# A change to a kernel

A Trainium2 kernel in raw Bass. Each change is traced through the code before it is run; then its result is given, and at the end why.

## The inputs

From the reference program:

~~~python
kernel_name = 'mk_early_fusion_d1_tok_img1024_r4_9262cf'
~~~

The reference program's inputs, by name, type and shape:

~~~text
x: float32 [32, 3, 96, 96]
txt: float32 [32, 77, 256]
L0_tok_ln1_g: float32 [768]
L0_tok_ln1_b: float32 [768]
L0_tok_W_proj: float32 [768, 256]
L0_tok_b_proj: float32 [256]
L0_tok_ln2_g: float32 [256]
L0_tok_ln2_b: float32 [256]
L0_tok_cls_token: float32 [1, 1, 256]
L0_tok_pos_emb: float32 [1, 37, 256]
L0_attn_ln_gamma: float32 [256]
L0_attn_ln_beta: float32 [256]
L0_attn_w_qkv: float32 [256, 3072]
L0_attn_w_out: float32 [1024, 256]
L0_ffn_gate_w: float32 [16, 256]
L0_ffn_gate_b: float32 [16]
L0_ffn_We1: float32 [16, 256, 128]
L0_ffn_be1: float32 [16, 128]
L0_ffn_We2: float32 [16, 128, 256]
L0_ffn_be2: float32 [16, 256]
L0_ffn_We3: float32 [16, 256, 128]
L0_ffn_be3: float32 [16, 128]
L0_ffn_ws1: float32 [256, 256]
L0_ffn_bs1: float32 [256]
L0_ffn_ws2: float32 [256, 256]
L0_ffn_bs2: float32 [256]
L0_ffn_ws3: float32 [256, 256]
L0_ffn_bs3: float32 [256]
~~~

## The kernel

This version passes the check below. Parts that the changes do not touch are left out, as marked.

~~~python
from contextlib import ExitStack
import concourse.bass as bass
# ... lines 3 to 8 stand in the diff
AX = mybir.AxisListType
B, C, IMG, PATCH = 32, 3, 96, 16
SIDE = IMG // PATCH
NP = SIDE * SIDE
TXT = 77
N = NP + 1 + TXT
D = 256
KD = D // 128
HEADS, DH = 16, 64
HALF = DH // 2
QUADS = HEADS // 4
SCALE = DH ** -0.5
E, G4, EPG = 16, 4, 4
INTER = 128
SHC = 2
GB = 4
GROUPS = B // GB
GT = GB * N
HB = B // 2
PR = HB * SIDE
PCH = 2 * C
EPS = 1e-5
# ... lines 31 to 36 stand in the diff
TILES = (B * N * TOPK - E) // TS + E
ONE = D + E
IDS = ONE + 1
# ... lines 40 to 54 left out
        self.sem = ctx.enter_context(nc.semaphore(name))
    def by(self, ins, count=1):
        self.given += count
        ins.then_inc(self.sem, count)
    def at(self, g, n):
        return g * self.per_pass + (n + self.start)
LATE_KEYS = [("rank",), ("cT",), ("y", "b", 0), ("y", "b", 1)]
def pe_bank_schedule():
# ... lines 63 to 90 left out
    for kc in range(KD):
# ... lines 92 to 98 left out
    for kc in range(KD):
# ... lines 100 to 103 left out
        for half in range(2):
# ... lines 105 to 113 left out
    count = per_bank(lambda key: key[0] in ("xT", "qk") or key[0] == "v" and key[1] < 2), per_bank(lambda key: key in LATE_KEYS)
    return turns, uses, *count
def early_fusion_program(nc, a, out, zscr, hrows, xrows, yrows):
    TURN, USES, AHEAD, LATE = pe_bank_schedule()
    ctx = ExitStack()
    with ctx:
        def sb(name, shape, dt=F32):
            return ctx.enter_context(nc.sbuf_tensor(name, shape, dt))
        def sem(name):
            return ctx.enter_context(nc.semaphore(name))
        signals = []
# ... lines 125 to 134 stand in the diff
        ws2 = sb("ws2", [128, SHC, D])
        gwT = sb("gwT", [128, KD, E])
        be2s = sb("be2s", [E + 1, D])
        bs1T = sb("bs1T", [128, SHC])
        bs3T = sb("bs3T", [128, SHC])
        lngT = sb("lngT", [128, KD])
        lnbT = sb("lnbT", [128, KD])
        gateb = sb("gateb", [128, E])
        cosT = sb("cosT", [128, N])
        sinT = sb("sinT", [128, N])
        ident = sb("ident", [128, 128])
        tri = sb("tri", [128, E, E])
        pos = sb("pos", [NP + 1, D])
        counts = sb("counts", [128, COUNTS])
        before = sb("before", [N, N])
# ... lines 150 to 153 left out
        qk_space = sb("qk_space", [128, 2 * (HEADS // 2) * GT])
        vp_space = sb("vp_space", [128, GB * HEADS * DH + 2 * HEADS * N])
        rope_space = sb("rope_space", [128, (ROPES * 4 + 2 * 2) * GT])
        o_space = sb("o_space", [128, HEADS * DH])
# ... lines 158 to 166 stand in the diff
        gate = sb("gate", [128, 8, GB, E])
        few = sb("few", [128, 8, GB, G4])
        chosen = sb("chosen", [128, GB, E])
# ... lines 170 to 180 left out
        def view(space, at, p, shape):
            size = 1
            for s in shape:
                size *= s
# ... lines 185 to 190 stand in the diff
        rotated = view(rope_space, 0, 128, [ROPES, 2, 2, GT])
# ... lines 192 to 198 stand in the diff
        shid = view(o_space, 0, 128, [SHC, GT])
        rows = view(vp_space, GB * HEADS * DH + HEADS * N, 128, [GB, ROW])
# ... lines 201 to 213 stand in the diff
        e_hidT = place(qk_space, 128, [2, TS])
        e_xT = place(qk_space, 128, [2, KD, TS])
        e_y = place(qk_space, 128, [UNROLL, D])
        at = 0
        e_rows = place(vp_space, 128, [UNROLL, ROW])
        pad_rows = place(vp_space, 128, [ROW])
        e_wid = place(vp_space, 128, [UNROLL, 2])
        t_small = place(vp_space, 1, [8, TILES + 2 * UNROLL])
        t_e = place(vp_space, 1, [4, E])
        assert at <= GB * HEADS * DH
        t_cmp = view(rope_space, 0, 1, [TILES * E])
        e_trash = sb("e_trash", [128, UNROLL])
        e_id = sb("e_id", [128, UNROLL], U32)
        f_h = place(vp_space, 128, [PLACES, GB, D])
        f_y = [view(space, i * GB * TOPK * D, 128, [GB, TOPK, D]) for space in (qk_space, rope_space) for i in range(2)]
        IMGF = C * PATCH * IMG
        img = [view(s, 0, PR, [C, PATCH, SIDE, PATCH]) for s in (qk_space, vp_space)]
        PF = C * PATCH * PATCH
        wp = view(vp_space, IMGF, 128, [PCH, D])
# ... lines 233 to 239 stand in the diff
        tok_small = place(o_space, PR, [4, 2, SIDE])
        ps = ctx.enter_context(nc.psum_tensor("ps", [128, 8, 512], F32))
        img_in = [sem("img0_in"), sem("img1_in")]
        wp_in = sem("wp_in")
        ident_in = sem("ident_in")
# ... lines 245 to 250 stand in the diff
        experts_in = sem("experts_in")
        consts = sem("consts")
        z_out = [sem("z0_out"), sem("z1_out")]
# ... lines 254 to 256 left out
        z_rstd, z_norm, z_scaled, z_done = sem("z_rstd"), sem("z_norm"), sem("z_scaled"), sem("z_done")
        h_in = sem("h_in")
        h_stored = sem("h_stored")
        full = [signal(f"bank{i}_full", USES[i], AHEAD[i]) for i in range(8)]
        taken = [signal(f"bank{i}_taken", USES[i], AHEAD[i]) for i in range(8)]
        h_ready = signal("h_ready", 1, 1)
        ln = {}
        for k in "af":
            parts = 1 if k == "a" else 2
            ln[k] = {n: signal(f"{k}_{n}", c, c if k == "a" else 1)
                     for n, c in (("stats", GB), ("mv", GB), ("ve", parts), ("rstd", parts), ("norm", GB))}
        a_v1, a_v2, a_v3, a_r2, a_r12 = (signal(n, 1, 1) for n in ("a_v1", "a_v2", "a_v3", "a_r2", "a_r12"))
        ahead = [h_ready, a_v1, a_v2, a_v3, a_r2, a_r12, *ln["a"].values()]
        restacked = []
# ... lines 271 to 279 stand in the diff
        s_rec = signal("s_rec", GB)
        acc_half = signal("acc_half", 2 * 2)
        gate_step = signal("gate_step", GATE_STEPS)
        gate_exp = signal("gate_exp", 1)
        scattered = signal("scattered", 16 * TOPK * GB, 0)
        lists_done = signal("lists_done", 1)
# ... lines 286 to 305 left out
        def await_full(eng, g, key):
            bank = TURN[key][0]
            eng.wait_ge(full[bank].sem, bank_value(full, g, key, 1))
            return bank
        def await_taken(eng, g, key):
            bank = TURN[key][0]
            eng.wait_ge(taken[bank].sem, bank_value(taken, g, key, 1))
        def claim(g, key):
            bank = TURN[key][0]
            value = bank_value(taken, g, key, 0)
            if not (isinstance(value, int) and value == 0):
                nc.tensor.wait_ge(taken[bank].sem, value)
            return bank
# ... lines 319 to 357 left out
        def _(sp):
            load_images(sp, 0)
            load_images(sp, 1)
            for kc in range(KD):
# ... lines 362 to 368 stand in the diff
            sp.dma_start(sinT[:, :], a["sinT"]).then_inc(tables_in, 16)
            sp.dma_start(tri[:, :, :].rearrange("p a b -> p (a b)"), a["tri"].partition_broadcast(128)).then_inc(tables_in, 16)
            sp.dma_start(pos[0:NP, :], a["L0_tok_pos_emb"][0, 1:NP + 1, :]).then_inc(tables_in, 16)
# ... lines 372 to 378 left out
            sp.dma_start(number[:, :], a["number"]).then_inc(tables_in, 16)
            for c in range(KD):
                sp.dma_start(gwT[:, c, :], a["L0_ffn_gate_w"][:, c * 128:(c + 1) * 128].rearrange("e k -> k e"),
# ... lines 382 to 395 stand in the diff
            sp.wait_ge(z_done, 1)
            store_image_tokens(0)
            sp.wait_ge(z_out[0], 16)
            def load_tokens(g, src):
                sp.dma_start(h[0:NP, :, :], zscr[src, :, :].rearrange("b n d -> n b d")).then_inc(h_in, 16)
                sp.dma_start(h[NP:NP + 1, :, :], a["L0_tok_cls_token"][0, :, :].unsqueeze(1).to_broadcast([1, GB, D])).then_inc(h_in, 16)
                sp.dma_start(h[NP + 1:N, :, :], a["txt"][src, :, :].rearrange("b n d -> n b d")).then_inc(h_in, 16)
            def restack(g):
                for j in range(QUADS):
                    for half in range(2):
                        sp.wait_ge(rope_sum.sem, rope_sum.at(g, 2 * (2 * j + 1) + half + 1))
                        for r in range(4):
                            to = (r % 2) * DH + half * HALF
                            restacked[j % ROPES].by(sp.dma_start(qkr[to:to + HALF, :, 2 * j + r // 2, :],
                                                                 rotated[HALF * r:HALF * (r + 1), j % ROPES, :, half, :]), 16)
            load_tokens(-1, slice(0, GB))
# ... lines 412 to 417 stand in the diff
                    await_taken(sp, g, ("wo", GB - 1))
                    load_tokens(g, bass.ds((g + 1) * GB, GB))
                    restack(g)
# ... lines 421 to 436 left out
            def load_results(t):
                sp.dma_start(f_y[t % PLACES][0:N, :, :, :].rearrange("n b c d -> n b (c d)"),
                             yrows[t * TOPK * GT:(t + 1) * TOPK * GT, :].rearrange("(b n c) d -> n b (c d)", b=GB, c=TOPK)).then_inc(f_in[t % PLACES], 16)
# ... lines 440 to 453 left out
        def _(pool):
            for s in signals:
                if s not in ahead and s.start:
# ... lines 457 to 461 left out
            def tokenizer_power(ve_sem, rstd_sem, half, k):
                pool.wait_ge(ve_sem, half + 1)
                q = 2 * half + k
                nc.gpsimd.tensor_tensor(tok_small[:, q, 1, :], tok_small[:, q, 0, :], minus_half[0:PR, 0:SIDE],
# ... lines 466 to 472 stand in the diff
                done.by(nc.gpsimd.tensor_tensor(ln_small[0:N, k, dst, lo:hi], ln_small[0:N, k, src, lo:hi],
                                                minus_half[0:N, lo:hi], ALU.pow))
# ... lines 475 to 477 left out
            def rotate(g, tiles_of_heads):
                for i in tiles_of_heads:
                    j, which = divmod(i, 2)
                    t, other = rotated[:, j % ROPES, which, :, :], product[:, i % 2, :, :]
                    pool.wait_ge(rope_mul.sem, rope_mul.at(g, 2 * i + 2))
                    rope_sum.by(nc.gpsimd.tensor_tensor(t[:, 0, :], t[:, 0, :], other[:, 0, :], ALU.subtract))
                    for half in range(2):
                        await_taken(pool, g, ("qk", i, half))
# ... lines 486 to 516 left out
        def _(act):
# ... lines 518 to 526 left out
            for t, name in ((bproj, "L0_tok_b_proj"), (g2, "L0_tok_ln2_g"), (b2, "L0_tok_ln2_b")):
                act.dma_start(t, a[name].partition_broadcast(PR)).then_inc(tok_in, 16)
            act.wait_ge(tok_in, 16 * 9)
            for t in range(2 * SIDE):
                act.wait_ge(p_turned, t + 1)
                if t >= 2:
                    act.wait_ge(p_proj, t - 1)
                for m in range(PCH):
# ... lines 535 to 552 stand in the diff
                    for r in range(4):
                        await_taken(act, g, ("s", b, r))
                        p = prob[0:N, b % 2, r, :, :]
                        s_exp.by(nc.scalar.activation(p, p, ACT.Exp, scale=SCALE))
# ... lines 557 to 563 stand in the diff
                        await_full(act, g, ("o", b - 1, 1))
                    for r in range(4):
                        bank = await_full(act, g, ("pT", b, r))
                        taken[bank].by(nc.scalar.copy(probT[0:N, r, :], ps[0:N, bank, 0:4 * N]))
# ... lines 568 to 572 left out
                if not prepare:
                    for half, name in enumerate(("L0_ffn_be1", "L0_ffn_be3")):
                        act.dma_start(b13[:, :, half * INTER:(half + 1) * INTER], a[name].partition_broadcast(128)).then_inc(biases_in, 16)
                for kc in range(KD):
                    bank = await_full(act, g, ("fT", kc))
                    taken[bank].by(nc.scalar.copy(fT[:, kc, :], ps[:, bank, 0:GT]))
                def silu(q):
                    key = f"s{q}"
                    bias = bs1T[:, q:q + 1]
                    bank = await_full(act, g, (key, 1))
                    taken[bank].by(nc.scalar.activation(sil[:, q % 2, :], ps[:, bank, 0:GT], ACT.Silu, bias=bias))
                await_taken(act, g, ("gate",))
# ... lines 585 to 589 left out
                bank = await_full(act, g, ("cT",))
                taken[bank].by(nc.scalar.copy(cT, ps[0:E + 1, bank, 0:GT]))
                act.wait_ge(acc_half.sem, acc_half.at(g, 2 * 2))
                for p in range(2):
                    await_taken(act, g, ("y", "b", p))
                act.dma_start((hrows[bass.ds(g, 1), :, :, :] if prepare else hrows[g:g + 1, :, :, :]).rearrange("o n b d -> n (o b) d"),
                              h2[0:N, :, :]).then_inc(h_stored, 16)
# ... lines 597 to 600 left out
            def step(at, turn, k):
                t = at(0)
                if live(t):
                    passed(act, e_turned, t)
                    passed(act, e_h_done, at(2))
                    nc.scalar.copy(e_xT[:, k % 2, :, :].rearrange("p c t -> p (c t)"), ps[:, k % 2, 0:KD * TS]).then_inc(e_xT_done, 1)
# ... lines 607 to 613 left out
                if live(t):
                    passed(act, e_hid_turned, t)
                    passed(act, e_y_full, at(4))
                    nc.scalar.copy(e_hidT[:, k % 2, :], ps[:, 4 + k % 2, 0:TS]).then_inc(e_hidT_done, 1)
# ... lines 618 to 624 left out
        def _(dve):
# ... lines 626 to 630 left out
            def patch_variance(half):
# ... lines 632 to 635 left out
                nc.vector.tensor_scalar(tok_small[:, 2 * half, 0, :], tok_mv[:, 2 * half, :, 1], EPS, None, ALU.add).then_inc(p_ve, 1)
            def patch_norm(t):
# ... lines 638 to 640 left out
                nc.vector.tensor_scalar(patch[:, t % 2, :].rearrange("p (c a q) -> p c a q", c=C, a=PATCH), img[half][:, :, :, w, :],
                                        tok_mv[:, 2 * half, w, 0:1], tok_small[:, 2 * half, 1, w:w + 1],
                                        ALU.subtract, ALU.mult).then_inc(p_norm, 1)
            def token_stats(t):
                half, w = divmod(t, SIDE)
                dve.wait_ge(p_proj, t + 1)
                nc.vector.tensor_tensor(z[half][:, w, :], ps[0:PR, 4 + t % 2, 0:D], bproj, ALU.add).then_inc(z_bias, 1)
                dve.wait_ge(z_bias, t + 1)
                nc.vector.bn_stats(tok_stats[:, 2 * half + 1, w, 0:6], z[half][:, w, :]).then_inc(z_stats, 1)
            def token_variance(half):
# ... lines 651 to 655 left out
                nc.vector.tensor_scalar(tok_small[:, q, 0, :], tok_mv[:, q, :, 1], EPS, None, ALU.add).then_inc(z_ve, 1)
            def token_norm(half):
                q = 2 * half + 1
                dve.wait_ge(z_rstd, half + 1)
                for w in range(SIDE):
                    zz = z[half][:, w, :]
                    nc.vector.tensor_scalar(zz, zz, tok_mv[:, q, w, 0:1], tok_small[:, q, 1, w:w + 1], ALU.subtract, ALU.mult).then_inc(z_norm, 1)
            def token_gain(half):
                dve.wait_ge(z_norm, SIDE * (half + 1))
                zz = z[half][:, :, :]
                nc.vector.tensor_tensor(zz, zz, g2.unsqueeze(1).to_broadcast([PR, SIDE, D]), ALU.mult).then_inc(z_scaled, 1)
            def token_bias(half):
                dve.wait_ge(z_scaled, half + 1)
                zz = z[half][:, :, :]
                nc.vector.tensor_tensor(zz, zz, b2.unsqueeze(1).to_broadcast([PR, SIDE, D]), ALU.add).then_inc(z_done, 1)
# ... lines 671 to 690 left out
            def normalise(g):
# ... lines 692 to 711 left out
                a_r12.by(nc.vector.tensor_tensor(sm[:, 6, :], sm[:, 1, :], sm[:, 5, :], ALU.mult))
                own(a_r12, 1)
                for b in range(GB):
                    s["norm"].by(nc.vector.tensor_scalar(xn[0:N, b, :], h[0:N, b, :], ln_mv[0:N, 0, b, 0:1], sm[:, 6, b:b + 1],
                                                         ALU.subtract, ALU.mult))
            def prepare_next(g):
                dve.wait_ge(h_in, g * 48 + 96)
                h_ready.by(nc.vector.tensor_tensor(h[0:NP + 1, :, :], h[0:NP + 1, :, :],
                                                   pos[:, :].unsqueeze(1).to_broadcast([NP + 1, GB, D]), ALU.add))
                dve.wait_ge(h_ready.sem, h_ready.at(g, 1))
                normalise(g)
            cos = cosT[:, :].unsqueeze(1).to_broadcast([128, GB, N])
# ... lines 724 to 729 stand in the diff
                    moved = restacked[j % ROPES]
                    if not (isinstance(g, int) and j < ROPES):
                        dve.wait_ge(moved.sem, moved.at(g, 8 * 16 * (j // ROPES)))
                    if not (isinstance(g, int) and i < 2):
                        dve.wait_ge(rope_sum.sem, rope_sum.at(g, 2 * (i - 2) + 2))
                    for half, (first, second) in enumerate(((cos, sin), (sin, cos))):
                        bank = await_full(dve, g, ("qk", i, half))
                        x = by_image(ps[:, bank, 0:GT])
                        t = product[:, i % 2, :, :] if half else rotated[:, j % ROPES, which, :, :]
                        rope_mul.by(nc.vector.tensor_tensor(by_image(t[:, 0, :]), x, first, ALU.mult))
                        taken[bank].by(nc.vector.tensor_tensor(by_image(t[:, 1, :]), x, second, ALU.mult))
            def body(g, prepare):
                def own(s, n):
                    dve.wait_ge(s.sem, s.at(g, n))
                def centre(b):
                    for r in range(4):
                        bank = await_full(dve, g, ("s", b, r))
# ... lines 747 to 754 left out
                def token_stats(b):
                    await_taken(dve, g, ("wo", b))
                    ln["f"]["stats"].by(nc.vector.bn_stats(ln_stats[0:N, 1, b, :], h2[0:N, b, :]))
                def token_variance(part):
# ... lines 759 to 763 left out
                    both = slice(2 * part, 2 * part + 2)
                    ln["f"]["ve"].by(nc.vector.tensor_scalar(ln_small[0:N, 1, 0, both], ln_mv[0:N, 1, both, 1], EPS, None, ALU.add))
                def token_norm(part):
                    dve.wait_ge(ln["f"]["rstd"].sem, ln["f"]["rstd"].at(g, part + 1))
# ... lines 768 to 776 stand in the diff
                    if b == 0:
                        dve.wait_ge(lists_done.sem, lists_done.at(g, 0))
                    if b + 1 < GB:
                        centre(b + 1)
                    dve.wait_ge(s_exp.sem, s_exp.at(g, 4 * b + 4))
                    s_sum.by(nc.vector.tensor_reduce(ssum[0:N, b % 2, :, :], prob[0:N, b % 2, :, :, :], AX.X, ALU.add))
# ... lines 783 to 788 stand in the diff
                        taken[bank].by(nc.vector.tensor_tensor(
                            o[0:N, c * 512:(c + 1) * 512].rearrange("p (j r d) -> p j r d", j=2, r=4),
                            ps[0:N, bank, :].rearrange("p (j r d) -> p j r d", j=2, r=4), inv, ALU.mult))
                    if b:
                        add_attention(b - 1)
# ... lines 794 to 799 stand in the diff
                token_stats(GB - 1)
                token_variance(1)
                token_norm(1)
                def gated(q):
                    key = f"s{q}"
                    bias, dst = bs3T[:, q:q + 1], shid[:, q, :]
                    await_taken(dve, g, (key, 1))
                    bank = await_full(dve, g, (key, 3))
                    taken[bank].by(nc.vector.scalar_tensor_tensor(dst, ps[:, bank, 0:GT], bias, sil[:, q % 2, :], ALU.add, ALU.mult))
                summed = []
                def add_out(e):
                    for p in range(2):
                        bank = await_full(dve, g, ("y", e, p))
                        for bb in range(2):
                            b = 2 * p + bb
                            if summed:
                                own(acc_half, 2 * (len(summed) - 1) + p + 1) if bb == 0 else await_taken(dve, g, ("y", summed[-1], p))
# ... lines 817 to 833 left out
                G = [gate[0:N, i, :, :] for i in range(8)]
# ... lines 835 to 839 left out
                def centre_logits():
                    bank = await_full(dve, g, ("gate",))
# ... lines 842 to 886 left out
                def list_rows():
                    bank = await_full(dve, g, ("rank",))
                    rank = ps[0:N, bank, 0:GB * E].rearrange("p (b e) -> p b e", b=GB)
                    place = G[1]
                    step(nc.vector.tensor_tensor(place, rank, next_row[0:N, :].unsqueeze(1).to_broadcast([N, GB, E]), ALU.add))
                    step(nc.vector.tensor_tensor(gate[0:N, 4:6, :, :], gate[0:N, 6:8, :, :],
                                                 place.unsqueeze(1).to_broadcast([N, TOPK, GB, E]), ALU.mult))
                    step(nc.vector.tensor_reduce(row_f[0:N, :, :], gate[0:N, 4:6, :, :], AX.X, ALU.add))
                    step(nc.vector.tensor_scalar(row_of[0:N, :, :], row_f[0:N, :, :], 1.0, None, ALU.subtract))
                    step(nc.vector.tensor_tensor(rows[0:N, :, IDS:ROW], G[6], over(number[0:N, 0:GB], E), ALU.add))
                    taken[bank].by(nc.vector.tensor_tensor(next_row[:, :], next_row[:, :], ps[:, bank, GB * E:(GB + 1) * E], ALU.add))
                    await_taken(dve, g, ("rank",))
                    step(nc.vector.tensor_scalar(number[0:N, 0:GB], number[0:N, 0:GB], float(TOPK * GT), None, ALU.add))
                    assert steps[0] == gate_step.per_pass, steps
                centre_logits()
                if prepare:
# ... lines 903 to 908 stand in the diff
                    rotate(g, range(QUADS))
                choose_experts()
                if prepare:
                    rotate(g, range(QUADS, 2 * QUADS))
# ... lines 913 to 918 stand in the diff
            token_gain(1)
            token_bias(1)
            rotate(-1, range(2, 2 * QUADS))
            passes(dve, body)
            steps = [0]
            def step(ins):
                ins.then_inc(tables_step, 1)
                steps[0] += 1
# ... lines 927 to 973 left out
            def step(at, turn, k):
# ... lines 975 to 979 left out
                if live(t2):
# ... lines 981 to 983 left out
                    nc.vector.tensor_tensor(e_hid[:, j, :], e_hb[:, j, 0:INTER], e_hb[:, j, INTER:2 * INTER], ALU.mult).then_inc(e_hid_done, 1)
                if live(t1):
# ... lines 986 to 990 left out
                    nc.vector.tensor_scalar(e_wid[:, j, 1:2], e_rows[:, j, IDS:ROW][:, bass.ds(e1, 1)], 1.0, None, ALU.mult).then_inc(e_wid_done, 1)
                if live(t1):
# ... lines 993 to 995 left out
                    nc.vector.tensor_tensor(e_hb[:, j, :], ps[:, 2 + j, 0:2 * INTER],
                                            b13[:, bass.ds(e1, 1), :].rearrange("p o n -> p (o n)"), ALU.add).then_inc(e_biased, 1)
                if live(t3):
# ... lines 999 to 1003 left out
                    nc.vector.scalar_tensor_tensor(e_trash[:, j:j + 1], e_wid[:, j, 1:2], float(TRASH), trash, ALU.is_ge, ALU.mult).then_inc(e_trash_done, 1)
                    passed(dve, e_trash_done, t3)
                    nc.vector.tensor_tensor(e_id[:, j:j + 1], e_wid[:, j, 1:2], e_trash[:, j:j + 1], ALU.add).then_inc(e_id_done, 1)
                    passed(dve, e_y_full, t3)
                    nc.vector.tensor_scalar(e_y[:, j, :], ps[:, 6 + j % 2, 0:D], e_wid[:, j, 0:1], None, ALU.mult).then_inc(e_y_done, 1)
            tiles(dve, step, 3)
            for t in range(GROUPS):
                k = t % PLACES
                dve.wait_ge(f_in[k], 32 * (t // PLACES + 1))
                nc.vector.tensor_tensor(f_h[0:N, k, :, :], f_h[0:N, k, :, :], f_y[k][0:N, :, 0, :], ALU.add).then_inc(f_half, 1)
                dve.wait_ge(f_half, t + 1)
                nc.vector.tensor_tensor(f_h[0:N, k, :, :], f_h[0:N, k, :, :], f_y[k][0:N, :, 1, :], ALU.add).then_inc(f_sum, 1)
        @block.tensor
        def _(pe):
            pe.wait_ge(ident_in, 16)
            def turn(t):
# ... lines 1020 to 1022 left out
                for m in range(PCH):
                    last = nc.tensor.transpose(ps[:, 2 * (t % 2) + m // 3, (m % 3) * PR:(m % 3 + 1) * PR],
                                               patch[:, t % 2, m * 128:(m + 1) * 128], ident[0:PR, 0:PR])
                last.then_inc(p_turned, 1)
            def project(t):
# ... lines 1028 to 1030 left out
                for m in range(PCH):
                    last = nc.tensor.matmul(ps[0:PR, 4 + t % 2, 0:D], patchT[:, t % 2, m, :], wp[:, m, :],
                                            start=(m == 0), stop=(m == PCH - 1))
                last.then_inc(p_proj, 1)
# ... lines 1035 to 1040 left out
            def turn_tokens(g, key, x, s, images=range(GB)):
                pe.wait_ge(s.sem, s.at(g, images[-1] + 1))
                for kc in range(KD):
                    bank = TURN[(key, kc)][0] if images[0] else claim(g, (key, kc))
                    for b in images:
                        last = nc.tensor.transpose(ps[:, bank, b * N:(b + 1) * N], x[0:N, b, kc * 128:(kc + 1) * 128], ident[0:N, 0:N])
                    if images[-1] == GB - 1:
                        full[bank].by(last)
            def over_features(bank, w, x):
                for kc in range(KD):
                    last = nc.tensor.matmul(ps[:, bank, 0:GT], w(kc), x[:, kc, :], start=(kc == 0), stop=(kc == KD - 1))
                full[bank].by(last)
# ... lines 1053 to 1074 stand in the diff
                    cols = slice(b * N, (b + 1) * N)
                    for r in range(4):
                        claim(g, ("s", b, r))
                    for j in range(QUADS):
                        for r in range(4):
                            rows = slice(DH * (r % 2), DH * (r % 2 + 1))
                            last = nc.tensor.matmul(ps[0:N, r, j * N:(j + 1) * N], qkr[rows, 0, 2 * j + r // 2, cols],
                                                    qkr[rows, 1, 2 * j + r // 2, cols], start=True, stop=True)
                            if j == QUADS - 1:
                                full[r].by(last)
                def turn_probs(b):
                    for r in range(4):
                        pe.wait_ge(s_exp.sem, s_exp.at(g, 4 * b + r + 1))
                        bank = claim(g, ("pT", b, r))
                        for j in range(QUADS):
                            last = nc.tensor.transpose(ps[0:N, bank, j * N:(j + 1) * N], prob[0:N, b % 2, r, j, :], ident[0:N, 0:N])
                        full[bank].by(last)
                def attend(b):
                    for r in range(4):
                        await_taken(pe, g, ("pT", b, r))
                    for c in range(2):
                        bank = claim(g, ("o", b, c))
                        for i in range(8):
                            head = 8 * c + i
                            j, r = divmod(head, 4)
                            last = nc.tensor.matmul(ps[0:N, bank, i * DH:(i + 1) * DH], probT[0:N, r, j * N:(j + 1) * N],
                                                    vv[0:N, b, head * DH:(head + 1) * DH], start=True, stop=True)
                        full[bank].by(last)
                def turn_heads(b):
                    for c in range(2):
                        await_taken(pe, g, ("o", b, c))
                    for c in range(2):
                        bank = claim(g, ("oT", b, c))
                        for m in range(4):
                            chunk = 4 * c + m
                            last = nc.tensor.transpose(ps[:, bank, m * N:(m + 1) * N], o[0:N, chunk * 128:(chunk + 1) * 128], ident[0:N, 0:N])
                        full[bank].by(last)
                def project_heads(b):
                    for c in range(2):
# ... lines 1114 to 1126 stand in the diff
                            for n in range(2):
                                await_taken(pe, g if bb >= 2 else g - 1, ("v", bb, n))
                    if b + 1 < GB:
# ... lines 1130 to 1140 left out
                for kc in range(KD):
                    await_taken(pe, g, ("fT", kc))
                bank = claim(g, ("gate",))
                for b in range(GB):
                    for kc in range(KD):
                        last = nc.tensor.matmul(ps[0:N, bank, b * E:(b + 1) * E], fT[:, kc, b * N:(b + 1) * N], gwT[:, kc, :],
# ... lines 1147 to 1152 left out
                def out_rows(key, lhs, rhs):
                    for p in range(2):
                        bank = claim(g, ("y", key, p))
                        for bb in range(2):
                            b = 2 * p + bb
                            for c in range(len(lhs)):
                                last = nc.tensor.matmul(ps[0:N, bank, bb * D:(bb + 1) * D], lhs[c][:, b * N:(b + 1) * N], rhs[c],
# ... lines 1160 to 1164 left out
                for q in range(SHC):
                    await_taken(pe, g, (f"s{q}", 3))
# ... lines 1167 to 1178 left out
                for b in range(GB):
                    last = nc.tensor.matmul(ps[:, bank, GB * E:(GB + 1) * E], ones[0:N, :], chosen[0:N, b, :],
# ... lines 1181 to 1184 left out
                for b in range(GB):
                    last = nc.tensor.transpose(ps[0:E + 1, bank, b * N:(b + 1) * N], cw[0:N, b, :], ident[0:N, 0:N])
                full[bank].by(last)
                await_taken(pe, g, ("cT",))
                out_rows("b", [cT], [be2s[:, :]])
            passes(pe, body)
            pe.wait_ge(experts_in, 16 * 5)
            pe.wait_ge(tables_step, TABLE_STEPS)
            for key in [("rank",), ("cT",), ("y", "b", 0), ("y", "b", 1), ("s0", 1), ("s0", 3), ("s1", 1), ("s1", 3)]:
                await_taken(pe, GROUPS - 1, key)
            window = [None]
            def step(at, turn, k):
# ... lines 1197 to 1203 left out
                if live(t0):
                    moved_tile(pe, e_rows_in, k, turn(0))
                    passed(pe, e_xT_done, at(2))
                    for kc in range(KD):
                        last = nc.tensor.transpose(ps[:, k % 2, kc * TS:(kc + 1) * TS], e_rows[:, k, kc * 128:(kc + 1) * 128], ident[:, :])
                    last.then_inc(e_turned, 1)
                if live(t1):
# ... lines 1211 to 1213 left out
                    for kc in range(KD):
                        last = nc.tensor.matmul(ps[:, 2 + j, 0:2 * INTER], e_xT[:, j, kc, :],
                                                w13[:, bass.ds(e1, 1), kc, :].rearrange("p o n -> p (o n)"),
                                                start=(kc == 0), stop=(kc == KD - 1))
                    last.then_inc(e_h_done, 1)
# ... lines 1219 to 1232 left out
INPUTS = ["x", "txt", "L0_tok_ln1_g", "L0_tok_ln1_b", "L0_tok_W_proj", "L0_tok_b_proj", "L0_tok_ln2_g", "L0_tok_ln2_b",
          "L0_tok_cls_token", "L0_tok_pos_emb", "L0_attn_ln_gamma", "L0_attn_ln_beta", "L0_attn_w_qkv", "L0_attn_w_out",
          "L0_ffn_gate_w", "L0_ffn_gate_b", "L0_ffn_We1", "L0_ffn_be1", "L0_ffn_We2", "L0_ffn_be2", "L0_ffn_We3",
          "L0_ffn_be3", "L0_ffn_ws1", "L0_ffn_bs1", "L0_ffn_ws2", "L0_ffn_bs2", "L0_ffn_ws3", "L0_ffn_bs3"]
def shape_constants():
    import numpy as np
    inv = (1.0 / 10000.0 ** (np.arange(0, DH, 2, dtype=np.float32) / np.float32(DH))).astype(np.float32)
# ... lines 1240 to 1246 stand in the diff
                                      np.arange(COUNTS - COUNT_FULL) * TS]).astype(np.float32),
            "before": np.triu(np.ones((N, N), np.float32), 1),
            "number": np.concatenate([(TOPK * (np.arange(GB)[None, :] * N + np.arange(128)[:, None])),
                                      TRASH + np.arange(128)[:, None]], axis=1).astype(np.float32),
            "tri": (np.arange(E)[None, :] < np.arange(E)[:, None]).astype(np.float32).reshape(-1)}
def kernel(**inputs):
    import numpy as np
# ... lines 1254 to 1269 left out
~~~

## The check

Each version is built for the chip and then run in the instruction-level simulator with its race detector on. The run must end, and the outputs must be finite and agree with the reference within bounds. A version can fail by a data race, a semaphore race, a deadlock, NaN or inf, wrong values, a read of memory that it has not written, or a refusal by the build. The simulator fills memory that was never written with NaN and refuses most reads of bytes that still belong to an earlier tile.

## Change 1, to the kernel above

~~~diff
--- before.py
+++ after.py
@@ -3,6 +3,7 @@
 from concourse import mybir
 from concourse.alu_op_type import AluOpType as ALU
 F32 = mybir.dt.float32
+F16 = mybir.dt.float16
 I32 = mybir.dt.int32
 U32 = mybir.dt.uint32
 ACT = mybir.ActivationFunctionType
@@ -31,6 +32,10 @@
 OC = HEADS * DH // 128
 ROPES = 2
 TABLES = 18
+SPLIT = ((0, 0), (0, 1), (1, 0))
+W_SCALE = 256.0
+V_SCALE = 16.0
+CHUNK = 1024
 TS = 128
 TOPK = 2
 CAP = B * N + TS
@@ -125,10 +130,8 @@
         def signal(name, per_pass, start=1):
             signals.append(Signal(nc, ctx, name, per_pass, start))
             return signals[-1]
-        wqk = sb("wqk", [128, KD, 2, 2, HEADS * HALF])
-        wv = sb("wv", [128, KD, HEADS * DH])
-        wout = sb("wout", [128, OC, D])
-        w13 = sb("w13", [128, E, KD, 2 * INTER])
+        w_parts = sb("w_parts", [128, 2, KD * 4 * HEADS * HALF + KD * HEADS * DH + OC * D], F16)
+        w13_space = sb("w13_space", [128, E * KD * 2 * INTER])
         we2 = sb("we2", [128, E, D])
         ws1 = sb("ws1", [128, KD, SHC * INTER])
         ws3 = sb("ws3", [128, KD, SHC * INTER])
@@ -158,9 +161,9 @@
         h = sb("h", [128, GB, D])
         h2 = sb("h2", [128, GB, D])
         xn = sb("xn", [128, GB, D])
-        xT = sb("xT", [128, KD, GT])
+        xT = sb("xT", [128, 2, KD, GT], F16)
         probT_space = sb("probT_space", [128, 4 * 4 * N])
-        oT_space = sb("oT_space", [128, OC * N])
+        oT = sb("oT", [128, 2, OC, N], F16)
         smax = sb("smax", [128, 2, 4, 4])
         ssum = sb("ssum", [128, 2, 4, 4])
         srec = sb("srec", [128, 2, 4, 4])
@@ -185,6 +188,14 @@
             flat = space[0:p, at:at + size]
             names = " ".join(f"d{i}" for i in range(len(shape)))
             return flat.rearrange(f"p ({names}) -> p {names}", **{f"d{i}": s for i, s in enumerate(shape)})
+        at = 0
+        def place(space, p, shape):
+            nonlocal at
+            size = 1
+            for n in shape:
+                size *= n
+            at += size
+            return view(space, at - size, p, shape)
         qkr = view(qk_space, 0, 128, [2, HEADS // 2, GT])
         vv = view(vp_space, 0, 128, [GB, HEADS * DH])
         prob = view(vp_space, GB * HEADS * DH, 128, [2, 4, 4, N])
@@ -192,7 +203,25 @@
         product = view(rope_space, ROPES * 4 * GT, 128, [2, 2, GT])
         o = o_space
         probT = view(probT_space, 0, 128, [4, 4 * N])
-        oT = view(oT_space, 0, 128, [OC, N])
+        w13 = view(w13_space, 0, 128, [E, KD, 2 * INTER])
+        at = 0
+        wqk32 = place(w13_space, 128, [KD, 2, 2, HEADS * HALF])
+        wv32 = place(w13_space, 128, [KD, HEADS * DH])
+        wout32 = place(w13_space, 128, [OC, D])
+        W_COLUMNS = at
+        at = 0
+        def parts(shape):
+            nonlocal at
+            size = 1
+            for n in shape:
+                size *= n
+            at += size
+            names = " ".join(f"d{i}" for i in range(len(shape)))
+            return w_parts[:, :, at - size:at].rearrange(f"p x ({names}) -> p x {names}", **{f"d{i}": n for i, n in enumerate(shape)})
+        wqk = parts([KD, 2, 2, HEADS * HALF])
+        wv = parts([KD, HEADS * DH])
+        wout = parts([OC, D])
+        xT32 = view(rope_space, 6 * GT, 128, [KD, GT])
         sil = view(rope_space, 0, 128, [2, GT])
         fT = view(rope_space, 4 * GT, 128, [KD, GT])
         cT = probT[0:E + 1, 0, :]
@@ -201,13 +230,6 @@
         cw = rows[:, :, D:IDS]
         pairs = view(vp_space, GB * HEADS * DH, 128, [2, GB, G4, G4])
         at = 0
-        def place(space, p, shape):
-            nonlocal at
-            size = 1
-            for n in shape:
-                size *= n
-            at += size
-            return view(space, at - size, p, shape)
         b13 = place(qk_space, 128, [E, 2 * INTER])
         e_hb = place(qk_space, 128, [2, 2 * INTER])
         e_hid = place(qk_space, 128, [2, INTER])
@@ -233,7 +255,7 @@
         patch = view(vp_space, IMGF + PCH * D, PR, [2, PF])
         z = [view(qk_space, IMGF, PR, [SIDE, D]), view(probT_space, 0, PR, [SIDE, D])]
         patchT = view(qk_space, IMGF + SIDE * D, 128, [2, PCH, PR])
-        bproj, g2, b2 = (view(oT_space, i * D, PR, [D]) for i in range(3))
+        bproj, g2, b2 = (view(rope_space, 4 * GT + i * D, PR, [D]) for i in range(3))
         at = 0
         tok_stats = place(o_space, PR, [4, SIDE, C * 6])
         tok_mv = place(o_space, PR, [4, SIDE, 2])
@@ -245,6 +267,7 @@
         tok_in = sem("tok_in")
         tables_in = sem("tables_in")
         wqk_in = sem("wqk_in")
+        w_scaled, w_high, w_low = sem("w_scaled"), sem("w_high"), sem("w_low")
         wv_in = sem("wv_in")
         wout_in = sem("wout_in")
         shared_in = sem("shared_in")
@@ -271,9 +294,11 @@
         for n in range(ROPES):
             moves = 8 * 16 * len(range(n, QUADS, ROPES))
             restacked.append(signal(f"restacked{n}", moves, moves))
+        x_high, x_low = (signal(n, KD, KD) for n in ("x_high", "x_low"))
+        o_high = signal("o_high", 2 * GB)
         rope_mul = signal("rope_mul", 2 * 2 * QUADS, 2 * 2 * QUADS)
         rope_sum = signal("rope_sum", 2 * 2 * QUADS, 2 * 2 * QUADS)
-        ahead += [rope_mul, rope_sum, *full, *taken, *restacked]
+        ahead += [x_high, x_low, rope_mul, rope_sum, *full, *taken, *restacked]
         s_max = signal("s_max", 4 * GB)
         s_exp = signal("s_exp", 4 * GB)
         s_sum = signal("s_sum", GB)
@@ -362,7 +387,7 @@
                 for which in range(2):
                     for half in range(2):
                         sp.dma_start(
-                            wqk[:, kc, which, half, :].rearrange("k (h i) -> k h i", i=HALF),
+                            wqk32[:, kc, which, half, :].rearrange("k (h i) -> k h i", i=HALF),
                             a["L0_attn_w_qkv"][kc * 128:(kc + 1) * 128, which * HEADS * DH:(which + 1) * HEADS * DH]
                             .rearrange("k (h f i) -> k f h i", f=2, i=HALF)[:, half, :, :]).then_inc(wqk_in, 16)
             sp.dma_start(cosT[:, :], a["cosT"]).then_inc(tables_in, 16)
@@ -382,14 +407,10 @@
                               allow_slow_non_contiguous=True).then_inc(tables_in, 16)
             sp.dma_start(be2s[0:E, :], a["L0_ffn_be2"]).then_inc(tables_in, 16)
             sp.dma_start(be2s[E:E + 1, :], a["L0_ffn_bs2"].unsqueeze(0)).then_inc(tables_in, 16)
-            sp.dma_start(wv[:, :, :], a["L0_attn_w_qkv"][:, 2 * HEADS * DH:].rearrange("(c k) n -> k c n", c=KD)).then_inc(wv_in, 16)
-            sp.dma_start(wout[:, :, :], a["L0_attn_w_out"].rearrange("(c k) n -> k c n", c=OC)).then_inc(wout_in, 16)
+            sp.dma_start(wv32, a["L0_attn_w_qkv"][:, 2 * HEADS * DH:].rearrange("(c k) n -> k c n", c=KD)).then_inc(wv_in, 16)
+            sp.dma_start(wout32, a["L0_attn_w_out"].rearrange("(c k) n -> k c n", c=OC)).then_inc(wout_in, 16)
             for w, name in ((ws1, "L0_ffn_ws1"), (ws3, "L0_ffn_ws3"), (ws2, "L0_ffn_ws2")):
                 sp.dma_start(w[:, :, :], a[name].rearrange("(c k) n -> k c n", k=128)).then_inc(shared_in, 16)
-            for half, name in enumerate(("L0_ffn_We1", "L0_ffn_We3")):
-                for c in range(KD):
-                    sp.dma_start(w13[:, :, c, half * INTER:(half + 1) * INTER],
-                                 a[name][:, c * 128:(c + 1) * 128, :].rearrange("e k n -> k e n")).then_inc(experts_in, 16)
             sp.dma_start(we2[:, :, :], a["L0_ffn_We2"].rearrange("e k n -> k e n")).then_inc(experts_in, 16)
             def store_image_tokens(half):
                 sp.dma_start(zscr[half * HB:(half + 1) * HB, :, :].rearrange("b (h w) d -> (b h) w d", w=SIDE), z[half]).then_inc(z_out[half], 16)
@@ -412,6 +433,11 @@
             restack(-1)
             sp.wait_ge(z_done, 2)
             store_image_tokens(1)
+            sp.wait_ge(w_low, W_COLUMNS // CHUNK)
+            for half, name in enumerate(("L0_ffn_We1", "L0_ffn_We3")):
+                for c in range(KD):
+                    sp.dma_start(w13[:, :, c, half * INTER:(half + 1) * INTER],
+                                 a[name][:, c * 128:(c + 1) * 128, :].rearrange("e k n -> k e n")).then_inc(experts_in, 16)
             sp.wait_ge(z_out[1], 16)
             def body(g, prepare):
                 if prepare:
@@ -466,7 +492,14 @@
                                         ALU.pow).then_inc(rstd_sem, 1)
             tokenizer_power(p_ve, p_rstd, 0, 0)
             tokenizer_power(p_ve, p_rstd, 1, 0)
+            def split_low(i):
+                pool.wait_ge(w_high, i + 1)
+                cols = slice(i * CHUNK, (i + 1) * CHUNK)
+                nc.gpsimd.tensor_tensor(w_parts[:, 1, cols], w13_space[:, cols], w_parts[:, 0, cols], ALU.subtract).then_inc(w_low, 1)
+            split_low(0)
             tokenizer_power(z_ve, z_rstd, 0, 1)
+            for i in range(1, W_COLUMNS // CHUNK):
+                split_low(i)
             def power(g, k, src, dst, wait, done, images=(0, GB), part=0):
                 pool.wait_ge(wait.sem, wait.at(g, part + 1))
                 lo, hi = images
@@ -535,18 +568,30 @@
                     last = nc.scalar.activation(patchT[:, t % 2, m, :], ps[:, 2 * (t % 2) + m // 3, (m % 3) * PR:(m % 3 + 1) * PR],
                                                 ACT.Identity, scale=g1T[:, m:m + 1], bias=b1T[:, m:m + 1])
                     last.then_inc(p_affine, 1)
+                i = t - 3
+                if 0 <= i < W_COLUMNS // CHUNK:
+                    act.wait_ge(*((wqk_in, 16 * 8) if i * CHUNK < KD * 4 * HEADS * HALF else
+                                  (wv_in, 16) if i * CHUNK < KD * 4 * HEADS * HALF + KD * HEADS * DH else (wout_in, 16)))
+                    cols = slice(i * CHUNK, (i + 1) * CHUNK)
+                    nc.scalar.activation(w13_space[:, cols], w13_space[:, cols], ACT.Copy, scale=W_SCALE).then_inc(w_scaled, 1)
+                    act.wait_ge(w_scaled, i + 1)
+                    nc.scalar.copy(w_parts[:, 0, cols], w13_space[:, cols]).then_inc(w_high, 1)
             act.wait_ge(tables_in, 16 * TABLES)
             def prepare_next(g):
                 for kc in range(KD):
                     bank = await_full(act, g, ("xT", kc))
-                    taken[bank].by(nc.scalar.activation(xT[:, kc, :], ps[:, bank, 0:GT], ACT.Identity,
+                    taken[bank].by(nc.scalar.activation(xT32[:, kc, :], ps[:, bank, 0:GT], ACT.Identity,
                                                         scale=lngT[:, kc:kc + 1], bias=lnbT[:, kc:kc + 1]))
+                for kc in range(KD):
+                    await_taken(act, g, ("xT", kc))
+                    x_high.by(nc.scalar.copy(xT[:, 0, kc, :], xT32[:, kc, :]))
                 take_v(g, (0, 1))
             def take_v(g, images):
                 for b in images:
                     for n in range(2):
                         bank = await_full(act, g, ("v", b, n))
-                        taken[bank].by(nc.scalar.copy(vv[0:N, b, n * 512:(n + 1) * 512], ps[0:N, bank, :]))
+                        taken[bank].by(nc.scalar.activation(vv[0:N, b, n * 512:(n + 1) * 512], ps[0:N, bank, :], ACT.Copy,
+                                                            scale=V_SCALE / W_SCALE))
             def body(g, prepare):
                 take_v(g, (2, 3))
                 def softmax_exp(b):
@@ -557,7 +602,7 @@
                 def take_oT(b):
                     for c in range(2):
                         bank = await_full(act, g, ("oT", b, c))
-                        taken[bank].by(nc.scalar.copy(oT[:, 4 * c:4 * c + 4, :], ps[:, bank, 0:4 * N].rearrange("p (m t) -> p m t", m=4)))
+                        o_high.by(nc.scalar.copy(oT[:, 0, 4 * c:4 * c + 4, :], ps[:, bank, 0:4 * N].rearrange("p (m t) -> p m t", m=4)))
                 softmax_exp(0)
                 for b in range(GB):
                     if b:
@@ -724,6 +769,10 @@
             sin = sinT[:, :].unsqueeze(1).to_broadcast([128, GB, N])
             def by_image(ap):
                 return ap.rearrange("p (b t) -> p b t", b=GB)
+            def split_tokens(g):
+                for kc in range(KD):
+                    dve.wait_ge(x_high.sem, x_high.at(g, kc + 1))
+                    x_low.by(nc.vector.tensor_tensor(xT[:, 1, kc, :], xT32[:, kc, :], xT[:, 0, kc, :], ALU.subtract))
             def rotate(g, tiles_of_heads):
                 for i in tiles_of_heads:
                     j, which = divmod(i, 2)
@@ -768,9 +817,16 @@
                     for b in (2 * part, 2 * part + 1):
                         ln["f"]["norm"].by(nc.vector.tensor_scalar(rows[0:N, b, 0:D], h2[0:N, b, :], ln_mv[0:N, 1, b, 0:1],
                                                                    ln_small[0:N, 1, 1, b:b + 1], ALU.subtract, ALU.mult))
+                def split_heads(b):
+                    for c in range(2):
+                        dve.wait_ge(o_high.sem, o_high.at(g, 2 * b + c + 1))
+                        bank = await_full(dve, g, ("oT", b, c))
+                        taken[bank].by(nc.vector.tensor_tensor(oT[:, 1, 4 * c:4 * c + 4, :], ps[:, bank, 0:4 * N].rearrange("p (m t) -> p m t", m=4),
+                                                               oT[:, 0, 4 * c:4 * c + 4, :], ALU.subtract))
                 def add_attention(b):
                     bank = await_full(dve, g, ("wo", b))
-                    taken[bank].by(nc.vector.tensor_tensor(h2[0:N, b, :], ps[0:N, bank, 0:D], h[0:N, b, :], ALU.add))
+                    taken[bank].by(nc.vector.scalar_tensor_tensor(h2[0:N, b, :], ps[0:N, bank, 0:D], 1.0 / (W_SCALE * V_SCALE),
+                                                                  h[0:N, b, :], ALU.mult, ALU.add))
                 dve.wait_ge(h_stored, g * 16 + 16)
                 centre(0)
                 for b in range(GB):
@@ -783,6 +839,8 @@
                     own(s_sum, b + 1)
                     s_rec.by(nc.vector.reciprocal(srec[0:N, b % 2, :, :], ssum[0:N, b % 2, :, :]))
                     own(s_rec, b + 1)
+                    if b:
+                        split_heads(b - 1)
                     for c in range(2):
                         bank = await_full(dve, g, ("o", b, c))
                         inv = srec[0:N, b % 2, :, 2 * c:2 * c + 2].rearrange("p r j -> p j r").unsqueeze(3).to_broadcast([N, 2, 4, DH])
@@ -794,6 +852,7 @@
                         token_stats(b - 1)
                     if b == 2:
                         token_variance(0)
+                split_heads(GB - 1)
                 nc.vector.memset(rows[:, :, ONE:ONE + 1], 1.0)
                 token_norm(0)
                 add_attention(GB - 1)
@@ -903,6 +962,8 @@
                     prepare_next(g)
                 for q in range(SHC):
                     gated(q)
+                if prepare:
+                    split_tokens(g)
                 add_out("s")
                 choose_groups()
                 if prepare:
@@ -913,6 +974,7 @@
                 list_rows()
                 add_out("b")
             prepare_next(-1)
+            split_tokens(-1)
             rotate(-1, range(2))
             token_variance(1)
             token_norm(1)
@@ -1053,22 +1115,28 @@
             def project_qk(g):
                 for kc in range(KD):
                     await_taken(pe, g, ("xT", kc))
+                pe.wait_ge(x_low.sem, x_low.at(g, KD))
                 for i in range(2 * QUADS):
                     j, which = divmod(i, 2)
                     for half in range(2):
-                        over_features(claim(g, ("qk", i, half)), lambda kc: wqk[:, kc, which, half, j * 128:(j + 1) * 128], xT)
+                        bank = claim(g, ("qk", i, half))
+                        for kc in range(KD):
+                            for wp, xp in SPLIT:
+                                last = nc.tensor.matmul(ps[:, bank, 0:GT], wqk[:, wp, kc, which, half, j * 128:(j + 1) * 128], xT[:, xp, kc, :],
+                                                        start=(kc == 0 and (wp, xp) == SPLIT[0]), stop=(kc == KD - 1 and (wp, xp) == SPLIT[-1]))
+                        full[bank].by(last)
             def project_v(g, images):
                 for b in images:
                     for n in range(2):
                         bank = claim(g, ("v", b, n))
                         for kc in range(KD):
-                            last = nc.tensor.matmul(ps[0:N, bank, :], xT[:, kc, b * N:(b + 1) * N], wv[:, kc, n * 512:(n + 1) * 512],
-                                                    start=(kc == 0), stop=(kc == KD - 1))
+                            for wp, xp in SPLIT:
+                                last = nc.tensor.matmul(ps[0:N, bank, :], xT[:, xp, kc, b * N:(b + 1) * N], wv[:, wp, kc, n * 512:(n + 1) * 512],
+                                                        start=(kc == 0 and (wp, xp) == SPLIT[0]), stop=(kc == KD - 1 and (wp, xp) == SPLIT[-1]))
                         full[bank].by(last)
             turn_tokens(-1, "xT", xn, ln["a"]["norm"])
-            pe.wait_ge(wqk_in, 16 * 8)
+            pe.wait_ge(w_low, W_COLUMNS // CHUNK)
             project_qk(-1)
-            pe.wait_ge(wv_in, 16)
             project_v(-1, (0, 1))
             def body(g, prepare):
                 def scores(b):
@@ -1114,13 +1182,14 @@
                         await_taken(pe, g, ("oT", b, c))
                     bank = claim(g, ("wo", b))
                     for c in range(OC):
-                        last = nc.tensor.matmul(ps[0:N, bank, 0:D], oT[:, c, :], wout[:, c, :], start=(c == 0), stop=(c == OC - 1))
+                        for wp, xp in SPLIT:
+                            last = nc.tensor.matmul(ps[0:N, bank, 0:D], oT[:, xp, c, :], wout[:, wp, c, :],
+                                                    start=(c == 0 and (wp, xp) == SPLIT[0]), stop=(c == OC - 1 and (wp, xp) == SPLIT[-1]))
                     full[bank].by(last)
                 for moved in restacked:
                     pe.wait_ge(moved.sem, moved.at(g, 0))
                 scores(0)
                 project_v(g, (2, 3))
-                pe.wait_ge(wout_in, 16)
                 for b in range(GB):
                     if b == 0:
                         for bb in range(GB):
@@ -1240,7 +1309,8 @@
     rows = np.arange(N)
     step = np.where(rows < NP, rows, np.where(rows == NP, 0, rows - 1)).astype(np.float32)
     angle = (inv[:, None] * step[None, :]).astype(np.float32)
-    return {"cosT": np.tile(np.cos(angle), (4, 1)).astype(np.float32), "sinT": np.tile(np.sin(angle), (4, 1)).astype(np.float32),
+    return {"cosT": np.tile(np.cos(angle), (4, 1)).astype(np.float32) / np.float32(W_SCALE),
+            "sinT": np.tile(np.sin(angle), (4, 1)).astype(np.float32) / np.float32(W_SCALE),
             "ident": np.eye(128, dtype=np.float32),
             "counts": np.concatenate([np.arange(E), np.arange(E) * CAP + 1, np.arange(TILES), np.arange(TILES) * TS,
                                       E - np.arange(E),
~~~

### Trace

1. Hunks in order.
- Constants: F16, SPLIT, W_SCALE, V_SCALE, CHUNK.
- Allocations: `wqk`, `wv`, `wout`, `w13` become `w_parts` (F16, two parts) and `w13_space`. `xT` and `oT` become two-part F16.
- `place` moves up. `wqk32`, `wv32`, `wout32` alias `w13_space`; `xT32` aliases `rope_space`; `bproj`, `g2`, `b2` move to `rope_space`.
- Semaphores `w_scaled`, `w_high`, `w_low`; signals `x_high`, `x_low`, `o_high`.
- SP: weights go to the fp32 views; the We1/We3 loads move behind `w_low`.
- Pool: `split_low`. ACT: weight scaling and high parts, `x_high`, scaled `take_v`, `o_high` in `take_oT`.
- DVE: `split_tokens`, `split_heads`, scaled `add_attention`.
- PE: three matmuls per product; the three weight waits become one `w_low` wait. Tables cos and sin are divided by 256.

2. Sizes. N = 36+1+77 = 114, GT = 456. The weight columns are 2·4·512 + 2·1024 + 8·256 = 4096+2048+2048 = 8192. `w_parts` takes 2·8192·2 = 32768 bytes per partition, and the three removed buffers took 16384+8192+8192 = 32768. `w13_space` holds 16·2·256 = 8192 columns, as `w13` did, and W_COLUMNS = 8192 fits it exactly. `xT` is 2·2·456·2 = 3648 bytes against 2·456·4 = 3648. `oT` is 2·8·114·2 = 3648 against 8·114·4 = 3648. SBUF use does not grow.

3. Names. `parts` places qk at 0..4096, v at 4096..6144, wout at 6144..8192, the same columns as the fp32 `place` calls. `at = 0` is reset before `wqk32`, before `parts`, and before `b13`. `parts` is later rebound by `parts = 1 if k == "a" else 2`, after its last call. `for wp, xp in SPLIT` makes `wp` local in three PE helpers, while `project(t)` keeps the outer image weight `wp`. Nothing breaks.

4. Weight split. ACT runs t = 0..11 with i = t-3, so i = 0..7 at t = 3..10, all eight chunks. Chunks 0..3 wait `wqk_in` 128 (8 DMAs of 16), 4 and 5 wait `wv_in` 16, 6 and 7 wait `wout_in` 16; each wait is for a full total. The in-place scale increments `w_scaled`, ACT waits i+1, and the copy increments `w_high`. Pool waits i+1, subtracts and increments `w_low`. Is a GpSimd read of a foreign core's partitions involved? No; the subtraction is lane by lane, from ACT's data under a semaphore. All operands are SBUF, so GpSimd may touch them. PE waits `w_low` at 8, which implies every high and low part, and covers the removed `wqk_in`, `wv_in` and `wout_in` waits.

5. Reuse of `w13_space`. Could We1/We3 land while parts are still being formed? SP issues them after `sp.wait_ge(w_low, 8)`, behind Pool's last read, and ACT's reads precede through `w_high`. Four loads plus `we2` still give `experts_in` 16·5. PE never reads the fp32 views. Closed.

6. Startup cycles. Pool blocks in `split_low(0)` until ACT's t = 3, which needs patch turns and projections for early t and weight DMAs that SP issues before `sp.wait_ge(z_done, 1)`. Both `p_rstd` powers precede it on Pool. The z power for half 0 follows one chunk, then `z_done` 1, the token load and `normalise(-1)`. Splits 1..7 wait only for ACT's loop, whose patch work needs no later Pool instruction in the printed lines. No cycle appears.

7. `bproj`, `g2`, `b2` sit at 1824..2592 of `rope_space`. `xT32` starts at 6·456 = 2736, and `rotate(-1, range(2))` has j = 0, so it writes 0..4GT and `product` at 8GT on. Both miss them. The first overlap is i = 2, which writes `rotated[1, 0]` at 1824..2736. On DVE it follows `token_gain(1)` and `token_bias(1)`, the last readers. Does the later write need a wait? It is a write after a read on one engine; the Trainium skill describes VectorE's queue as strict FIFO, with an op not starting before its predecessor's pipe empties unless "not held", and an element read by the earlier op enters the pipe ahead of the later op's result. Also `token_bias` waits `z_scaled`, so `g2` and `bproj` are finished. Only `b2` rests on order within the engine.

8. `xT32` occupies 6GT..8GT, which is `rotated[1, 1]`. `sil` is 0..2GT and `fT` 4GT..6GT, both clear. Its earlier tenants are i = 3 and i = 7, read by Pool and by restack DMAs. PE waits every `restacked` signal at the start of the body, and ACT's write of `xT32` waits for a transpose that PE issues later. The next `rotated[1, 1]` write needs ("qk", 3, 0) full, which PE gives only after `x_low`, so both reads of `xT32` are over. Closed by `pe.wait_ge(x_low.sem, x_low.at(g, KD))`.

9. Counts. `x_high` has per_pass 2 and start 2: `at(-1, 1)` = 1, `at(-1, 2)` = 2, `at(0, 1)` = 3, `at(6, 2)` = 16. Pass -1 supplies the start, and both signals are in `ahead`. `o_high` has 8 per pass and start 1: g = 0 waits 2..9, and Pool's initial loop treats it like `s_max`. ACT's `x_high` copy waits its own fp32 write through `await_taken(act, g, ("xT", kc))`. Overwriting `xT` is safe: PE's new transposes follow `project_v(g, (2, 3))` in program order and matmuls complete in order.

10. Heads. ACT copies the bank to `oT[:, 0]` and increments `o_high`; DVE waits it, reads the same bank and that copy, writes `oT[:, 1]` and increments `taken`. So the two bank reads are ordered, and there is still one `taken` per use. `project_heads` waits both `taken`, which covers both parts. Could DVE's `split_heads(b-1)` close a cycle? It comes after `centre(b+1)` and `s_exp` of b, so PE's scores and ACT's exps for b+1 are not held up by it. The single buffer `o` means `turn_heads(b-1)` must precede `attend(b)`; neither needs the split. ACT's exact place for `take_oT` is left out; nothing printed in its neighbourhood waits on a later DVE result.

11. `split_tokens(g)` sits after `gated` and before `add_out("s")`. It needs ACT's `prepare_next` and PE's turn of `xn`. If ACT ran `prepare_next` before `silu`, `take_v` would wait on V products behind all sixteen qk uses, which need DVE's `rotate` after `gated`; that order could not have run earlier either, so `silu` comes first. A turn of `xn` claiming a bank behind ("y", "s", p) would close a cycle, since DVE takes that bank afterwards. The bank turns and PE's lines there are left out, so this stays a residual doubt, not a finding.

12. Operands and values. Matmuls pair fp16 with fp16 into fp32 PSUM, with start on the first of six (or 24 for `wout`) and stop on the last. `scalar_tensor_tensor` in `add_attention` has one PSUM tensor and one SBUF tensor, which VectorE allows. Scaling: qk is 256 times, undone by the tables; `vv` is 16·v; the output is divided by 256·16. The missing low-by-low term is about 2^-22 relative, near fp32 rounding. Weights times 256 stay far from fp16's limit for ordinary weights.

13. Weighing. No certain fault was found. The riskiest new access is `xT32` over `rotated[1, 1]`, closed by the `restacked` waits before and the `x_low` wait after. The remaining doubt is a deadlock around `split_tokens` through unprinted bank turns. The forecast is a pass.

Verdict before the run: it passes the check (chance of passing: 77 in 100).

### Result

The version failed with a data race.

~~~text
RaceCondition: Single-core race (core 0)
WRITE(rope_space) without proper synchronization with prior op READ(rope_space) which is DVE instruction #145, but this WRITE is only synchronized with DVE instructions through #144.
Prior Instruction I-1792 : DVE TensorTensor wait:S[z_scaled]>=2 out=[dt.float32@probT_space_set:[[1824, 96], [1, 1536]]] in=[dt.float32@probT_space_set:[[1824, 96], [1, 1536]], dt.float32@rope_space_set+2336:[[5472, 96], [0, 6], [1, 256]]] op=AluOpType.add  update:S[z_done]++1
Current Instruction I-1796 : DVE TensorTensor out=[dt.float32@rope_space_set+2280:[[5472, 128], [1, 456]]] in=[dt.float32@ps_set+2048:[[4096, 128], [1, 456]], dt.float32@sinT_set:[[114, 128], [0, 4], [1, 114]]] op=AluOpType.mult  update:S[bank4_taken]++1
~~~

## Trying a fix

The message names the pair that step 7 dismissed. I-1792 is `token_bias(1)`: it reads `b2` at 2336..2592 of `rope_space` and raises `z_done`. I-1796, the current instruction, is `rotate`'s sine product for i = 2, half 0; `rotated[:, 1, 0, 1, :]` starts at 1824 + 456 = 2280 and runs to 2736, over all of `b2`. Nothing after #145 waits for it; queue order does not count. Moving `bproj, g2, b2` from `oT_space` to `rope_space` set this off. `bproj` and `g2` are already closed by the waits on `z_bias` and `z_scaled`. A repair can make DVE see `z_done` at 2 before its `rotate(-1, range(2, 2 * QUADS))`. The first two tiles stay clear of 1824..2592, and `xT32` is closed through `x_low`, so one wait suffices.

~~~diff
--- before.py
+++ after.py
@@ -981,4 +981,5 @@
             token_gain(1)
             token_bias(1)
+            dve.wait_ge(z_done, 2)
             rotate(-1, range(2, 2 * QUADS))
             passes(dve, body)
~~~

`token_bias(0)` and `token_bias(1)` each add one to `z_done`, both earlier on DVE, so the value 2 is always reached and the new wait closes no cycle. It orders the last read of `b2` before every later `rotate` write. No count or space changes. What remains is a fault this race hid, chiefly a deadlock around `split_tokens` through left-out bank turns, or a value bound; neither shows in the printed lines, so a pass is likelier. Chance of passing: 84 in 100.

The patched version passed the check.

The passing run confirms that a DVE wait on `z_done` at 2 closes the reported race, and that neither a deadlock around `split_tokens` nor a value fault lay behind it; the patched version was not run on a chip. The patch cures the fault and keeps every line of the change. It gives up only the overlap between the end of `token_bias(1)` and the first multiply of the next `rotate`. The forecast's count for `token_bias(0)` rests on a left-out call, though SP's wait on `z_done` at 1 makes it likely.

## Why change 1 failed

The deciding rule comes from the message: program order on DVE does not order a later write behind an earlier read; a wait that is met only once that read has finished does. Before the change the rows lay in `oT_space`, which `rotate` never writes; ACT's `take_oT` rewrote it much later. For a chip the case is open: the Trainium skill's VectorE page says that an op that is not held starts earlier, and the stale data that it reports between two DVE ops was seen in reads after a write.

The trace in hindsight. Step 7 found the exact pair and then closed it: "Only `b2` rests on order within the engine." It took a FIFO queue for an order between a read and a later write, and leaned on the drain, although the VectorE page exempts an op that is not held. All operands here start in quadrant 0, so nothing printed shows the first multiplies of i = 2 to be held. The kernel's own waits between dependent DVE ops, such as `dve.wait_ge(z_scaled, half + 1)`, showed the convention. The step needed to look for a DVE wait on `z_done` between `token_bias(1)` and `rotate`; the printed waits on it stand on SP, and the one for 2 comes there after `restack(-1)`, which itself waits for the sums of this `rotate`, so it cannot order it.

Step 11's doubt about a deadlock around `split_tokens` does not hold: the patched version keeps those lines and passes. Step 13 named `xT32` the riskiest access, although its chain through `x_low` and the bank's full signal is complete, while `b2` had no chain at all.

To carry over. When a change moves a buffer into a space that the same VectorE stream later overwrites, check that VectorE waits, before the first overwrite, for a count that is reached only once the buffer's last reader has finished. Queue order on VectorE does not satisfy the race detector for a write after a read.
